# A change to a kernel

A Trainium2 kernel in raw Bass. Each change is traced through the code before it is run; then its result is given, and at the end why.

## The inputs

From the reference program:

~~~python
kernel_name = 'mk_decoder_postln_d1_seqx_r8_2e690f'
~~~

The reference program's inputs, by name, type and shape:

~~~text
x: float32 [16, 64, 512]
ctx_4096: float32 [16, 64, 512]
L0_xattn_Wq: float32 [1536, 512]
L0_xattn_Wk: float32 [384, 512]
L0_xattn_Wv: float32 [384, 512]
L0_xattn_Wo: float32 [512, 1536]
L0_ffn_w1q: float32 [1376, 128]
L0_ffn_a1: float32 [2, 512]
L0_ffn_b1: float32 [1376, 2]
L0_ffn_w3q: float32 [1376, 128]
L0_ffn_a3: float32 [2, 512]
L0_ffn_b3: float32 [1376, 2]
L0_ffn_w2q: float32 [512, 344]
L0_ffn_a2: float32 [2, 1376]
L0_ffn_b2: float32 [512, 2]
~~~

## The kernel

This version passes the check below. Parts that the changes do not touch are left out, as marked.

~~~python
from contextlib import ExitStack
import numpy as np
import concourse.bass as bass
from concourse import mybir
F32 = mybir.dt.float32
F32R = mybir.dt.float32r
I32 = mybir.dt.int32
ALU = mybir.AluOpType
ACT = mybir.ActivationFunctionType
AX = mybir.AxisListType
P = 128
B, S, D = 16, 64, 512
ROWS = B * S
NT = ROWS // P
HR = ROWS // 2
TH = NT // 2
KD = D // P
H, KV, HD = 16, 4, 96
G = H // KV
CH = G * HD // P
F = 1376
FQ = F // 4
FC = 3
FW = [128, 128, 96]
FQP = sum(FW)
NF = 4 * FC
# ... lines 27 to 32 left out
W = 512
# ... lines 34 to 53 left out
def decoder_layer(nc, xT, xN, ctxT, wqT, wkT, wvT, woT, w1T, w3T, w2T, a13, a2, bb, b2, fwd, inv, ctab, consts, out):
    ctx = ExitStack()
    with ctx:
        arena = ctx.enter_context(nc.sbuf_tensor("arena", [P, 212800 // 4], F32))
        base = nc.sbuf_base - 212800
        def at(name, offset, shape, dt=F32):
            return nc.alloc_sbuf_tensor_at(name, [P] + shape, dt, offset=base + offset)
        oROW, oSTG, oKC, oVB, oS, oU = 0, 16384, 24576, 57344, 81920, 114688
        rows = at("rows", oROW, [NT, D])
        stg = at("stg", oSTG, [4, W])
        KC = at("KC", oKC, [2, KV, ROWS])
# ... lines 65 to 67 left out
        X = at("X", oU, [KD, 2, HR])
# ... lines 69 to 81 left out
        WF = at("WF", oU + 83520, [4, D])
        CORR = at("CORR", oKC, [2, D + 8])
        REP = at("REP", oKC + 4160, [2, D + 8])
        E1 = at("E1", oKC + 8320, [2, D])
        E2 = at("E2", oKC + 12416, [D])
        TE = at("TE", oKC + 14464, [2, LAGS + 7])
# ... lines 88 to 100 stand in the diff
        A13S = at("A13S", oS + 27136, [KD, 96], F32R)
# ... lines 102 to 122 stand in the diff
        ngm = at("ngm", oC + 608, [2, 1])
        es6 = at("es6", oC + 640, [2, TOPK])
        ssum = at("ssum", oC + 704, [NT])
        rsum = at("rsum", oC + 736, [NT])
        nrs = at("nrs", oC + 768, [NT])
# ... lines 128 to 141 left out
        acc = [bank("acc0"), bank("acc1")]
        sc = [bank("sc0"), bank("sc1")]
        pt = [bank("pt0"), bank("pt1")]
        pv = [bank("pv0"), bank("pv1")]
        dftb = [sc[0], sc[1], pt[0], pt[1]]
        def sem(name):
            return ctx.enter_context(nc.semaphore(name))
        stage_in = [sem(f"stage_in{i}") for i in range(4)]
        hi_done, lo_done = sem("hi_done"), sem("lo_done")
        x_in = [sem("x_in0"), sem("x_in1")]
        rows_in, const_in, ctab_in = sem("rows_in"), sem("const_in"), sem("ctab_in")
        folded, xhi_done, xlo_done = sem("folded"), sem("xhi_done"), sem("xlo_done")
        dft_ps, x_copied, squared, odd_sum = sem("dft_ps"), sem("x_copied"), sem("squared"), sem("odd_sum")
        corr_ps, even_copied, corr_built, topped = sem("corr_ps"), sem("even_copied"), sem("corr_built"), sem("topped")
        lag_exps, lag_diff, wf_done = sem("lag_exps"), sem("lag_diff"), sem("wf_done")
        wt_ps, wthi_done, wtlo_done = sem("wt_ps"), sem("wthi_done"), sem("wtlo_done")
        wdft_ps, prods, ysum, yhi_done, ylo_done = sem("wdft_ps"), sem("prods"), sem("ysum"), sem("yhi_done"), sem("ylo_done")
        inv_ps, combined, normed_rows = sem("inv_ps"), sem("combined"), sem("normed_rows")
        x1_ps, x1hi_done, x1lo_done = sem("x1_ps"), sem("x1hi_done"), sem("x1lo_done")
# ... lines 161 to 167 stand in the diff
        othi_done, otlo_done = sem("othi_done"), sem("otlo_done")
        x2_ps, x2hi_done, x2lo_done, xft_done, xfhi_done, xflo_done = (
            sem("x2_ps"), sem("x2hi_done"), sem("x2lo_done"), sem("xft_done"), sem("xfhi_done"), sem("xflo_done"))
        ta_ps, tahi_done, talo_done = sem("ta_ps"), sem("tahi_done"), sem("talo_done")
        gu_ps, silu_done, h_done, hhi_done, hlo_done = (
            sem("gu_ps"), sem("silu_done"), sem("h_done"), sem("hhi_done"), sem("hlo_done"))
        fold_done, hfhi_done, hflo_done, a2_ps = sem("fold_done"), sem("hfhi_done"), sem("hflo_done"), sem("a2_ps")
        t2_ps, t2hi_done, t2lo_done = sem("t2_ps"), sem("t2hi_done"), sem("t2lo_done")
        w2_ps, w2_read, stored = sem("w2_ps"), sem("w2_read"), sem("stored")
        dch, pch = sem("dve_chain"), sem("pool_chain")
        def flat(t):
            return t.rearrange("p a b -> p (a b)")
        items = []
        index = {}
        def add(kind, n, src, hi, lo):
            index[(kind, n)] = len(items)
            items.append((kind, src, hi, lo))
        def add_flat(kind, dram, hi, lo, width, step=W):
            for n in range((width + step - 1) // step):
                a, b = n * step, min(width, (n + 1) * step)
                add(kind, n, dram[:, a:b], hi[:, a:b], lo[:, a:b])
        add_flat("fwd", flat(fwd), flat(DThi[:]), flat(DTlo[:]), KD * 256)
        add_flat("wk", flat(wkT), flat(WKhi[:]), flat(WKlo[:]), KD * KV * HD)
        for c in range(KD):
            add("cx0", c, ctxT[:, c, 0:HR], CXhi[:, c, :], CXlo[:, c, :])
        add_flat("wv", flat(wvT), flat(WVhi[:]), flat(WVlo[:]), KD * KV * HD)
        add_flat("inv", flat(inv), flat(IThi[:]), flat(ITlo[:]), KD * 256)
# ... lines 195 to 206 stand in the diff
                a, b = n * W, min(NW1, (n + 1) * W)
                add(f"w1{w}", n, dram[:, a:b], W1hi[:, w * NW1 + a:w * NW1 + b], W1lo[:, w * NW1 + a:w * NW1 + b])
# ... lines 209 to 222 stand in the diff
        groups += [("kc", 0, m) for m in range(CH)] + [("vc", 0, t) for t in range(TH)]
        groups += [("kc", 1, m) for m in range(CH)] + [("vc", 1, t) for t in range(TH)]
        groups += [("kx", 0, m) for m in range(CH)] + [("vx", 0, t) for t in range(TH)]
        groups += [("q", 0, m) for m in range(CH)]
# ... lines 227 to 239 stand in the diff
            act = g[0] in by_act
            return sum((x[0] in by_act) == act for x in groups[:gidx[g] + 1])
        def acc_bank(g):
            return acc[gidx[g] % 2]
        tuses = [("corr", t) for t in range(NT)] + [("wt", t) for t in range(TH)] + [("inv", t) for t in range(TH)]
# ... lines 245 to 254 left out
        def _(sp):
            def load(kind):
                for n in range(count[kind]):
                    i = index[(kind, n)]
                    if i >= 4:
                        sp.wait_ge(lo_done, i - 3)
                    src = items[i][1]
                    sp.dma_start(stg[0:src.shape[0], i % 4, 0:src.shape[1]], src).then_inc(stage_in[i % 4], 16)
# ... lines 263 to 273 left out
            def move_k(part, h):
                for m in range(CH):
                    kind = ("kx", "kc")[part]
                    sp.wait_ge(acc_act, evac_count((kind, h, m)))
                    sp.dma_start(KC[32 * m:32 * m + 32, part, 3, h * HR:(h + 1) * HR],
                                 KC[96:128, part, m, h * HR:(h + 1) * HR]).then_inc(k_moved, 16)
            def move_q(s, m):
                sp.wait_ge(acc_act, evac_count(("q", s, m)))
                sp.dma_start(QC[32 * m:32 * m + 32, s % 2, :, 3, :],
                             QC[96:128, s % 2, :, m, :]).then_inc(q_moved[s % 2], 16)
            move_k(1, 0)
            move_k(1, 1)
            load("wq0")
            move_k(0, 0)
            for m in range(CH):
# ... lines 289 to 318 stand in the diff
            sp.wait_ge(stored, 16 * NT)
        @block.tensor
        def _(_pe):
            pe = nc.tensor
            def mm3(o, lhs, rhs, first, last):
                pe.matmul(o, lhs[0], rhs[0], start=first, stop=False)
                pe.matmul(o, lhs[0], rhs[1], start=False, stop=False)
                return pe.matmul(o, lhs[1], rhs[0], start=False, stop=last)
            def spectrum(h, done):
                for m in range(4):
                    part, im = divmod(m, 2)
                    for k in range(2):
                        kk = 2 * part + k
                        ins = mm3(dftb[m][:], (DThi[:, kk, im * P:(im + 1) * P], DTlo[:, kk, im * P:(im + 1) * P]),
# ... lines 333 to 340 left out
            def correlate(t):
                h = t // TH
                ps = begin_tbank(("corr", t))
# ... lines 344 to 379 left out
            def begin_acc(g):
                n = gidx[g]
                if n >= 2:
                    prev = groups[n - 2]
                    pe.wait_ge(acc_act if prev[0] in by_act else acc_dve, evac_count(prev))
                return acc[n % 2]
            def keys(kind, h, m):
                ps = begin_acc((kind, h, m))
                ops = (CXhi, CXlo) if kind == "kc" else (Shi[:, h], Slo[:, h])
                for k in range(KD):
                    ins = mm3(ps[:], (WKhi[:, k, m * P:(m + 1) * P], WKlo[:, k, m * P:(m + 1) * P]),
                              (ops[0][:, k, :], ops[1][:, k, :]), k == 0, k == KD - 1)
                ins.then_inc(acc_full, 1)
            def values(kind, h, t):
                ps = begin_acc((kind, h, t))
                ops = (CXhi, CXlo) if kind == "vc" else (Shi[:, h], Slo[:, h])
                for k in range(KD):
                    ins = mm3(ps[:, 0:KV * HD], (ops[0][:, k, t * P:(t + 1) * P], ops[1][:, k, t * P:(t + 1) * P]),
                              (WVhi[:, k, :], WVlo[:, k, :]), k == 0, k == KD - 1)
                ins.then_inc(acc_full, 1)
            def queries(s, m):
                v, h = divmod(s, 2)
                ps = begin_acc(("q", s, m))
                pe.wait_ge(lo_done, last_item(f"wq{v}"))
                for k in range(KD):
# ... lines 405 to 418 stand in the diff
            spectrum(0, dft_ps)
            pe.wait_ge(xlo_done, 8)
            pe.wait_ge(squared, 4)
            pe.wait_ge(x_copied, 4)
# ... lines 423 to 427 left out
            pe.wait_ge(lo_done, last_item("cx0"))
# ... lines 429 to 461 left out
            def score(n):
# ... lines 463 to 471 left out
                for u in range(4):
# ... lines 473 to 475 left out
                    ins = pe.matmul(sc[n % 2][:, u * P:(u + 1) * P], q, KC[0:HD, :, v, b * S:(b + 1) * S],
                                    start=True, stop=True)
                ins.then_inc(scored, 1)
            def turn_probs(n):
# ... lines 480 to 482 left out
                for u in range(4):
                    ins = pe.transpose(pt[n % 2][:, u * P:(u + 1) * P], PX[:, n % 2, u, :], ident)
                ins.then_inc(pt_ps, 1)
            def attend(n):
# ... lines 487 to 489 left out
                if n == 0:
                    pe.wait_ge(x1lo_done, NT)
                    pe.wait_ge(acc_dve, evac_count(("vx", 1, TH - 1)))
                if n >= 2:
                    pe.wait_ge(ot_read, n - 1)
                for j in range(2):
                    b = 8 * h + 2 * i + j
# ... lines 497 to 547 stand in the diff
                ins.then_inc(a2_ps, 1)
            def down(t):
                h = t // TH
# ... lines 551 to 588 stand in the diff
            def hi(kind, wait=None):
                for n in range(count[kind]):
                    i = index[(kind, n)]
                    _, src, dst, _ = items[i]
                    act.wait_ge(stage_in[i % 4], 16 * (i // 4 + 1))
                    act.activation(dst, stg[0:src.shape[0], i % 4, 0:src.shape[1]], ACT.Copy).then_inc(hi_done, 1)
            def x_hi(h):
                for k in range(4):
                    act.wait_ge(folded, 4 * h + k + 1)
                    act.activation(Shi[:, h, k, :], FOLD[:, k, :], ACT.Copy).then_inc(xhi_done, 1)
# ... lines 599 to 694 left out
            def exp_scores(n):
                act.wait_ge(max_ready, n + 1)
                if n >= 2:
                    act.wait_ge(pt_ps, n - 1)
                for u in range(4):
                    ins = act.activation(PX[:, n % 2, u, :], sc[n % 2][:, u * P:(u + 1) * P], ACT.Exp,
# ... lines 701 to 744 stand in the diff
                    act.wait_ge(ta_ps, 1)
                act.activation(X2hi[:, :, (t % TH) * P:(t % TH + 1) * P],
# ... lines 747 to 795 stand in the diff
            chain = [0]
            def link(ins):
                chain[0] += 1
                ins.then_inc(pch, 1)
                pool.wait_ge(pch, chain[0])
            def lo(kind):
                for n in range(count[kind]):
# ... lines 803 to 810 stand in the diff
                    elif kind in ("bb", "b2"):
                        full = BS if kind == "bb" else B2S
                        a = n * W if kind == "bb" else 0
                        w = src.shape[1]
                        pool.tensor_tensor(full[32:64, a:a + w], raw[32:64, :], full[32:64, a:a + w],
                                           ALU.subtract).then_inc(lo_done, 1)
                    else:
                        w = 4 if kind == "a13" else 2
                        d = dhi.rearrange("p (a c) -> p a c", c=32)[:, :, w:2 * w]
                        r = raw.rearrange("p (a c) -> p a c", c=32)[:, :, w:2 * w]
                        pool.tensor_tensor(d, r, d, ALU.subtract).then_inc(lo_done, 1)
# ... lines 822 to 863 left out
            pool.wait_ge(acc_full, gidx[("vc", 0, TH - 1)] + 1)
# ... lines 865 to 868 left out
            product_sums(1)
            lo("wq0")
            lo("wo0")
            def normalise(n):
# ... lines 873 to 921 stand in the diff
            chain = [0]
            def link(ins):
                chain[0] += 1
                ins.then_inc(dch, 1)
# ... lines 926 to 933 left out
            def build_corr(t):
                ps = tbank(("corr", t))
# ... lines 936 to 998 left out
            def layernorm(n):
                t0 = (n % 2) * TH
                link(dve.tensor_scalar(ve[:], mv[:, t0:t0 + TH, 1], EPS, None, ALU.add))
                link(dve.tensor_scalar(y0[:].bitcast(I32), ve[:].bitcast(I32), -0.5, RSQRT_BITS, ALU.mult, ALU.add))
                for _ in range(3):
                    link(dve.tensor_tensor(y1[:], y0[:], y0[:], ALU.mult))
                    link(dve.tensor_tensor(y1[:], y1[:], ve[:], ALU.mult))
                    link(dve.tensor_scalar(y1[:], y1[:], -0.5, 1.5, ALU.mult, ALU.add))
                    link(dve.tensor_tensor(y0[:], y0[:], y1[:], ALU.mult))
                for j in range(TH):
                    t = t0 + j
                    dve.tensor_scalar(rows[:, t, :], rows[:, t, :], mv[:, t, 0:1], y0[:, j:j + 1],
                                      ALU.subtract, ALU.mult).then_inc(normed_rows, 1)
# ... lines 1012 to 1063 left out
            def row_max(n):
# ... lines 1065 to 1068 left out
                dve.tensor_scalar(nb[:, n % 2, :], mx[:, n % 2, :], -SCALE, None, ALU.mult).then_inc(max_ready, 1)
            def probs_out(n):
                dve.wait_ge(pt_ps, n + 1)
                if n >= 2:
                    dve.wait_ge(pv_ps, n - 1)
                dve.tensor_copy(PT[:, n % 2, :], pt[n % 2][:]).then_inc(pt_read, 1)
            def sum_recip(n):
                dve.wait_ge(exped, n + 1)
# ... lines 1077 to 1087 stand in the diff
                dve.tensor_tensor(r, acc_bank(("wo", s, t))[:], r, ALU.add).then_inc(acc_dve, 1)
# ... lines 1089 to 1161 stand in the diff
        return np_.ascontiguousarray(a.T.reshape(-1, P, a.shape[0]).transpose(1, 0, 2))
    x = np_.asarray(inp["x"]).reshape(ROWS, D)
    c = np_.asarray(inp["ctx_4096"]).reshape(ROWS, D)
    order = np_.concatenate([np_.concatenate([np_.arange(HD) + HD * m, 3 * HD + 32 * m + np_.arange(32)]) for m in range(CH)])
    wq = np_.asarray(inp["L0_xattn_Wq"]).reshape(KV, G * HD, D)[:, order]
    wk = np_.asarray(inp["L0_xattn_Wk"])[order]
    wv = np_.asarray(inp["L0_xattn_Wv"])
    wo = np_.asarray(inp["L0_xattn_Wo"]).T.reshape(KV, G * HD, D)[:, order]
# ... lines 1170 to 1180 left out
    w2 = np_.asarray(inp["L0_ffn_w2q"])
# ... lines 1182 to 1184 left out
    a1, a3, a2 = (np_.asarray(inp["L0_ffn_" + n]) for n in ("a1", "a3", "a2"))
# ... lines 1186 to 1216 left out
def kernel(**inputs):
# ... lines 1218 to 1221 left out
    for name, a in _kernel_inputs(np, inputs).items():
        a = np.ascontiguousarray(a)
        arrays[f"in_{name}"] = a
        args.append(nc.dram_tensor(f"in_{name}", a.shape, mybir.dt.from_np(a.dtype), kind="ExternalInput").ap())
    args.append(nc.dram_tensor("out_rows", (ROWS, D), F32, kind="ExternalOutput").ap())
# ... lines 1227 to 1229 left out
~~~

## The check

Each version is built for the chip and then run in the instruction-level simulator with its race detector on. The run must end, and the outputs must be finite and agree with the reference within bounds. A version can fail by a data race, a semaphore race, a deadlock, NaN or inf, wrong values, a read of memory that it has not written, or a refusal by the build. The simulator fills memory that was never written with NaN and refuses most reads of bytes that still belong to an earlier tile. The race detector takes semaphore waits and drains, with what follows from them, as order. Queue order serves between TensorE's matmuls and transposes, except in the row-tile case below; on another engine it does not order a compute instruction's write after an earlier compute instruction's read, whatever the distance. It also counts as data races, when nothing orders them, two engines on one PSUM bank and 32-partition quadrant, reads included; two matmuls from different row tiles of one tiling mode into one bank and quadrant; and two Pool instructions in which different Q7 cores both read or both write the same 16 partitions, the cores being counted from each operand's start partition. A wait on an engine's compute instruction covers its earlier compute instructions. Most reads of SBUF or PSUM bytes last written under another tensor's name are refused, padding included.

## Change 1, to the kernel above

~~~diff
--- before.py
+++ after.py
@@ -88,13 +88,13 @@
         QC = at("QC", oU, [2, 8, G, S])
         WQhi = at("WQhi", oU + 16384, [KD, G * HD], F32R)
         WQlo = at("WQlo", oU + 22528, [KD, G * HD], F32R)
-        WOhi = at("WOhi", oU + 28672, [CH, D], F32R)
-        WOlo = at("WOlo", oU + 34816, [CH, D], F32R)
-        OTF = at("OTF", oU + 40960, [2, G, HR])
-        OThi = at("OThi", oU + 57344, [2, CH, HR], F32R)
-        OTlo = at("OTlo", oU + 69632, [2, CH, HR], F32R)
-        PX = at("PX", oU + 81920, [2, 4, P])
-        PT = at("PT", oU + 86016, [2, W])
+        WOhi = at("WOhi", oU + 28672, [2, CH, D], F32R)
+        WOlo = at("WOlo", oU + 40960, [2, CH, D], F32R)
+        OTF = at("OTF", oU + 53248, [4, G, P])
+        OThi = at("OThi", oU + 61440, [4, CH, P], F32R)
+        OTlo = at("OTlo", oU + 67584, [4, CH, P], F32R)
+        PX = at("PX", oU + 73728, [2, 4, P])
+        PT = at("PT", oU + 77824, [2, W])
         W1hi = at("W1hi", oS, [2 * 4 * FQP], F32R)
         W1lo = at("W1lo", oS + 11264, [2 * 4 * FQP], F32R)
         A2S = at("A2S", oS + 22528, [NF, 96], F32R)
@@ -102,21 +102,21 @@
         B2S = at("B2S", oS + 28672, [D], F32R)
         BS = at("BS", oU + 16384, [2 * 4 * FQP], F32R)
         W2hi = at("W2hi", oU + 28672, [FC, D], F32R)
-        W2lo = at("W2lo", oU + 34816, [FC, D], F32R)
+        W2lo = at("W2lo", oU + 40960, [FC, D], F32R)
         X2hi = at("X2hi", oKC, [KD, HR], F32R)
         X2lo = at("X2lo", oKC + 8192, [KD, HR], F32R)
-        XFhi = at("XFhi", oKC + 16384, [HR], F32R)
-        XFlo = at("XFlo", oKC + 18432, [HR], F32R)
-        TS = at("TS", oKC + 20480, [HR], F32R)
-        T2S = at("T2S", oKC + 22528, [HR], F32R)
-        SG = at("SG", oKC + 24576, [2, HR])
-        HF = at("HF", oKC + 28672, [2, HR])
+        XFhi = at("XFhi", oKC + 16384, [2, HR], F32R)
+        XFlo = at("XFlo", oKC + 20480, [2, HR], F32R)
+        TS = at("TS", oKC + 24576, [2, HR], F32R)
+        T2S = at("T2S", oKC + 28672, [2, HR], F32R)
         Hb = at("Hb", oVB, [4, HR])
         HShi = at("HShi", oVB + 8192, [2, HR], F32R)
         HSlo = at("HSlo", oVB + 12288, [2, HR], F32R)
         XFt = at("XFt", oVB + 16384, [2, P])
-        HFhi = at("HFhi", oU, [FC, HR], F32R)
-        HFlo = at("HFlo", oU + 6144, [FC, HR], F32R)
+        HFhi = at("HFhi", oU, [2, FC, HR], F32R)
+        HFlo = at("HFlo", oU + 53248, [2, FC, HR], F32R)
+        SG = at("SG", oU + 81920, [2, HR])
+        HF = at("HF", oU + 86016, [2, HR])
         oC = oU + 91712
         cst = at("cst", oC, [P + 1])
         T8 = at("T8", oC + 544, [2, 8])
@@ -161,7 +161,7 @@
         acc_full, acc_act, acc_dve = sem("acc_full"), sem("acc_act"), sem("acc_dve")
         k_moved = sem("k_moved")
         q_moved = [sem("q_moved0"), sem("q_moved1")]
-        o_moved = [sem("o_moved0"), sem("o_moved1")]
+        o_moved = [sem(f"o_moved{i}") for i in range(4)]
         scored, max_ready, exped, recips, p_normed = (
             sem("scored"), sem("max_ready"), sem("exped"), sem("recips"), sem("p_normed"))
         pt_ps, pt_read, pv_ps, ot_read = sem("pt_ps"), sem("pt_read"), sem("pv_ps"), sem("ot_read")
@@ -195,12 +195,10 @@
         for c in range(KD):
             add("cx1", c, ctxT[:, c, HR:ROWS], CXhi[:, c, :], CXlo[:, c, :])
         add_flat("wq0", flat(wqT[0]), flat(WQhi[:]), flat(WQlo[:]), KD * G * HD)
-        add_flat("wo0", flat(woT[0]), flat(WOhi[:]), flat(WOlo[:]), CH * D)
-        for v in range(1, KV + 1):
-            if v < KV:
-                add_flat(f"wq{v}", flat(wqT[v]), flat(WQhi[:]), flat(WQlo[:]), KD * G * HD)
-            if v >= 2:
-                add_flat(f"wo{v - 1}", flat(woT[v - 1]), flat(WOhi[:]), flat(WOlo[:]), CH * D)
+        add_flat("wo0", flat(woT[0]), flat(WOhi[:, 0]), flat(WOlo[:, 0]), CH * D)
+        for v in range(1, KV):
+            add_flat(f"wq{v}", flat(wqT[v]), flat(WQhi[:]), flat(WQlo[:]), KD * G * HD)
+            add_flat(f"wo{v}", flat(woT[v]), flat(WOhi[:, v % 2]), flat(WOlo[:, v % 2]), CH * D)
         NW1 = 4 * FQP
         for w, dram in ((0, w1T), (1, w3T)):
             for n in range(3):
@@ -209,14 +207,18 @@
         add("a13", 0, flat(a13), flat(A13S[:]), None)
         for n in range(3):
             add("a2", n, flat(a2[:, 4 * n:4 * n + 4]), flat(A2S[:, 4 * n:4 * n + 4]), None)
+        add_flat("w2", flat(w2T), flat(W2hi[:]), flat(W2lo[:]), FC * D)
         add("b2", 0, b2, B2S[0:96], None)
         for n in range(6):
             a, b = n * W, min(2 * NW1, (n + 1) * W)
             add("bb", n, bb[:, a:b], BS[0:96, a:b], None)
-        add_flat("w2", flat(w2T), flat(W2hi[:]), flat(W2lo[:]), FC * D)
+        TURN_AT = {2: 4, 4: 5, 6: 6, 8: 7}
+        LORA_AT = 10
+        DOWN_AT = {NF + 4: 0, NF + 6: 1, NF + 8: 2, NF + 10: 3}
         count = {}
         for kind, n in index:
             count[kind] = count.get(kind, 0) + 1
+        FFN_AT = {28: ["w10"], 29: ["w11"], 30: ["a13", "a2"], 31: ["w2"], 32: ["b2", "bb"]}
         def last_item(kind):
             return index[(kind, count[kind] - 1)] + 1
         groups = []
@@ -227,13 +229,15 @@
         groups += [("kx", 1, m) for m in range(CH)] + [("vx", 1, t) for t in range(TH)]
         NS = 2 * KV
         NQ = NS * 4
-        WOLAG = 6
-        for it in range(NQ + WOLAG):
+        def projected(it):
+            s, i = divmod(it, 4)
+            quads = [[4 * s - 3, 4 * s - 2], [4 * s - 1], [], [4 * s]][i]
+            return [n for n in quads if 0 <= n < NQ]
+        for it in range(NQ + 2):
             s, i = divmod(it, 4)
             if i >= 1 and s + 1 < NS:
                 groups.append(("q", s + 1, i - 1))
-            if it >= WOLAG:
-                groups.append(("wo",) + divmod(it - WOLAG, 4))
+            groups += [("wo",) + divmod(n, 4) for n in projected(it)]
         gidx = {g: n for n, g in enumerate(groups)}
         by_act = {"kc", "kx", "q"}
         def evac_count(g):
@@ -289,30 +293,21 @@
                 move_q(0, m)
             load("wo0")
             move_k(0, 1)
-            for it in range(NQ + WOLAG):
+            for it in range(NQ + 1):
                 s, i = divmod(it, 4)
                 if i == 2 and s % 2 == 0 and s // 2 + 1 < KV:
                     load(f"wq{s // 2 + 1}")
-                if i == 1 and s % 2 == 1 and 1 <= s // 2 < KV:
-                    load(f"wo{s // 2}")
+                if i == 0 and s % 2 == 1 and s // 2 + 1 < KV:
+                    load(f"wo{s // 2 + 1}")
                 if i >= 1 and s + 1 < NS:
                     move_q(s + 1, i - 1)
-                if i == 1 and 1 <= s <= NS:
-                    sp.wait_ge(ot_read, 4 * s)
+                if it >= 1:
+                    n = it - 1
+                    sp.wait_ge(ot_read, n + 1)
                     for c in range(CH):
-                        sp.dma_start(OTF[96:128, (s - 1) % 2, c, :],
-                                     OTF[32 * c:32 * c + 32, (s - 1) % 2, 3, :]).then_inc(o_moved[(s - 1) % 2], 16)
-                if it == 31:
-                    load("w10")
-                if it == 32:
-                    load("w11")
-                if it == 33:
-                    load("a13")
-                    load("a2")
-                    load("b2")
-                if it == 34:
-                    load("bb")
-            load("w2")
+                        sp.dma_start(OTF[96:128, n % 4, c, :], OTF[32 * c:32 * c + 32, n % 4, 3, :]).then_inc(o_moved[n % 4], 16)
+                for kind in FFN_AT.get(it, ()):
+                    load(kind)
             for t in range(NT):
                 sp.wait_ge(normed_rows, 2 * NT + t + 1)
                 sp.dma_start(out[t * P:(t + 1) * P, :], rows[:, t, :]).then_inc(stored, 16)
@@ -405,14 +400,15 @@
                     ins = mm3(ps[:], (WQhi[:, k, m * P:(m + 1) * P], WQlo[:, k, m * P:(m + 1) * P]),
                               (Shi[:, h, k, :], Slo[:, h, k, :]), k == 0, k == KD - 1)
                 ins.then_inc(acc_full, 1)
-            def project_out(s, t):
+            def project_out(n):
+                s, t = divmod(n, 4)
                 v = s // 2
                 ps = begin_acc(("wo", s, t))
                 pe.wait_ge(lo_done, last_item(f"wo{v}"))
-                pe.wait_ge(otlo_done, s + 1)
+                pe.wait_ge(otlo_done, n + 1)
                 for c in range(CH):
-                    ins = mm3(ps[:], (OThi[:, s % 2, c, t * P:(t + 1) * P], OTlo[:, s % 2, c, t * P:(t + 1) * P]),
-                              (WOhi[:, c, :], WOlo[:, c, :]), c == 0, c == CH - 1)
+                    ins = mm3(ps[:], (OThi[:, n % 4, c, :], OTlo[:, n % 4, c, :]),
+                              (WOhi[:, v % 2, c, :], WOlo[:, v % 2, c, :]), c == 0, c == CH - 1)
                 ins.then_inc(acc_full, 1)
             pe.wait_ge(lo_done, last_item("fwd"))
             pe.wait_ge(xlo_done, 4)
@@ -497,51 +493,58 @@
                     ins = pe.matmul(pv[n % 2][0:HD, j * 256:(j + 1) * 256], VB[:, b, v * HD:(v + 1) * HD],
                                     PT[:, n % 2, j * 256:(j + 1) * 256], start=True, stop=True)
                 ins.then_inc(pv_ps, 1)
-            for it in range(NQ + WOLAG):
+            for it in range(NQ + 2):
                 s, i = divmod(it, 4)
+                wo = projected(it)
                 if it < NQ:
                     score(it)
                 if 1 <= it <= NQ:
                     turn_probs(it - 1)
                 if i >= 1 and s + 1 < NS:
                     queries(s + 1, i - 1)
+                elif wo:
+                    project_out(wo.pop(0))
                 if 1 <= it <= NQ:
                     attend(it - 1)
-                if it >= WOLAG:
-                    project_out(*divmod(it - WOLAG, 4))
+                for n in wo:
+                    project_out(n)
             def turn_rows2(t):
-                n = t
-                if n >= 2:
-                    pe.wait_ge(x2lo_done, n - 1)
-                    pe.wait_ge(xft_done, n - 1)
-                else:
-                    pe.wait_ge(acc_dve, evac_count(groups[-1]))
-                if t == TH:
-                    pe.wait_ge(w2_read, 0) if False else None
+                if t >= 2:
+                    pe.wait_ge(x2lo_done, t - 1)
+                    pe.wait_ge(xft_done, t - 1)
                 pe.wait_ge(normed_rows, NT + t + 1)
                 for k in range(KD):
                     ins = pe.transpose(pv[t % 2][:, k * P:(k + 1) * P], rows[:, t, k * P:(k + 1) * P], ident)
                 ins.then_inc(x2_ps, 1)
             def lora_down(h):
+                if h == 0:
+                    pe.wait_ge(acc_dve, evac_count(groups[-1]))
+                    pe.wait_ge(acc_dve, evac_count(groups[-2]))
                 pe.wait_ge(x2lo_done, TH * (h + 1))
                 for k in range(KD):
                     pe.matmul(acc[0][0:96, :], A13S[:, k, :], X2hi[:, k, :], start=k == 0, stop=False)
                     ins = pe.matmul(acc[0][0:96, :], A13S[:, k, :], X2lo[:, k, :], start=False, stop=k == KD - 1)
                 ins.then_inc(ta_ps, 1)
-            def gate_up(h, n):
+            def gate_up(g):
+                h, n = divmod(g, NF)
                 c, q = divmod(n, 4)
-                g = h * NF + n
                 m = FW[c]
+                if n == 0:
+                    pe.wait_ge(xflo_done, TH * (h + 1))
                 if g >= 2:
                     pe.wait_ge(h_done, g - 1)
                 for w, ps in ((0, sc[g % 2]), (1, pt[g % 2])):
                     o = w * NW1 + q * FQP + c * P
-                    mm3(ps[0:m, :], (W1hi[:, o:o + m], W1lo[:, o:o + m]), (XFhi[:], XFlo[:]), True, False)
-                    ins = pe.matmul(ps[0:m, :], BS[0:96, o:o + m], TS[0:96, :], start=False, stop=True)
+                    mm3(ps[0:m, :], (W1hi[:, o:o + m], W1lo[:, o:o + m]), (XFhi[:, h, :], XFlo[:, h, :]), True, False)
+                    if n == 0 and w == 0:
+                        pe.wait_ge(talo_done, h + 1)
+                    ins = pe.matmul(ps[0:m, :], BS[0:96, o:o + m], TS[0:96, h, :], start=False, stop=True)
                 ins.then_inc(gu_ps, 1)
-            def lora2_down(h, n):
+            def lora2_down(g):
+                h, n = divmod(g, NF)
                 m = FW[n // 4]
-                g = h * NF + n
+                if h == 1 and n == 0:
+                    pe.wait_ge(t2lo_done, 1)
                 pe.wait_ge(hlo_done, g + 1)
                 pe.matmul(acc[1][0:96, :], A2S[0:m, n, :], HShi[0:m, g % 2, :], start=n == 0, stop=False)
                 ins = pe.matmul(acc[1][0:96, :], A2S[0:m, n, :], HSlo[0:m, g % 2, :], start=False, stop=n == NF - 1)
@@ -551,38 +554,37 @@
                 if t % TH == 0:
                     pe.wait_ge(lo_done, last_item("w2"))
                     pe.wait_ge(hflo_done, FC * (h + 1))
-                    pe.wait_ge(t2lo_done, h + 1)
-                if t % TH < 2:
-                    pe.wait_ge(x2lo_done, min(NT, TH * (h + 2)))
-                    pe.wait_ge(xft_done, min(NT, TH * (h + 2)))
-                if t >= 2:
+                if t < 2:
+                    pe.wait_ge(x2lo_done, NT)
+                    pe.wait_ge(xft_done, NT)
+                else:
                     pe.wait_ge(w2_read, t - 1)
                 ps = pv[t % 2]
                 cols = slice((t % TH) * P, (t % TH + 1) * P)
                 for c in range(FC):
                     m = FW[c]
-                    mm3(ps[:], (HFhi[0:m, c, cols], HFlo[0:m, c, cols]), (W2hi[0:m, c, :], W2lo[0:m, c, :]), c == 0, False)
-                pe.matmul(ps[:], T2S[0:96, cols], B2S[0:96, :], start=False, stop=True).then_inc(w2_ps, 1)
+                    mm3(ps[:], (HFhi[0:m, h, c, cols], HFlo[0:m, h, c, cols]), (W2hi[0:m, c, :], W2lo[0:m, c, :]), c == 0, False)
+                if t % TH == 0:
+                    pe.wait_ge(t2lo_done, h + 1)
+                pe.matmul(ps[:], T2S[0:96, h, cols], B2S[0:96, :], start=False, stop=True).then_inc(w2_ps, 1)
             pe.wait_ge(lo_done, last_item("bb"))
             pe.wait_ge(ot_read, NQ)
             for t in range(TH):
                 turn_rows2(t)
-            for h in range(2):
-                lora_down(h)
-                pe.wait_ge(talo_done, h + 1)
-                pe.wait_ge(xflo_done, TH * (h + 1))
-                for n in range(NF + 2):
-                    if n < NF:
-                        gate_up(h, n)
-                    if n >= 2:
-                        if h == 1 and n == 2:
-                            pe.wait_ge(t2lo_done, 1)
-                        lora2_down(h, n - 2)
-                if h == 0:
-                    for t in range(TH, NT):
-                        turn_rows2(t)
-                for t in range(TH):
-                    down(h * TH + t)
+            lora_down(0)
+            for g in range(2 * NF + 2):
+                if g < 2 * NF:
+                    gate_up(g)
+                if g >= 2:
+                    lora2_down(g - 2)
+                if g in TURN_AT:
+                    turn_rows2(TURN_AT[g])
+                if g == LORA_AT:
+                    lora_down(1)
+                if g in DOWN_AT:
+                    down(DOWN_AT[g])
+            for t in range(TH, NT):
+                down(t)
         @block.scalar
         def _(_act):
             act = nc.scalar
@@ -701,44 +703,39 @@
                                          bias=nb[:, n % 2, u:u + 1], scale=SCALE, accum_out=sm[:, n % 2, u:u + 1])
                 ins.then_inc(exped, 1)
             def output_out(n):
-                s, i = divmod(n, 4)
                 act.wait_ge(pv_ps, n + 1)
-                if i == 0 and s >= 2:
-                    act.wait_ge(otlo_done, s - 1)
-                act.activation(OTF[0:HD, s % 2, :, 2 * i * S:(2 * i + 2) * S].rearrange("p g (b r) -> p b g r", r=S),
+                if n >= 4:
+                    act.wait_ge(otlo_done, n - 3)
+                act.activation(OTF[0:HD, n % 4, :, :].rearrange("p g (b r) -> p b g r", r=S),
                                pv[n % 2][0:HD, :].rearrange("p (b g r) -> p b g r", g=G, r=S), ACT.Copy).then_inc(ot_read, 1)
-            def output_hi(s):
-                act.wait_ge(o_moved[s % 2], 48 * (s // 2 + 1))
-                if s >= 2:
-                    act.wait_ge(acc_full, gidx[("wo", s - 2, TH - 1)] + 1)
-                act.activation(OThi[:, s % 2], OTF[:, s % 2, 0:CH], ACT.Copy).then_inc(othi_done, 1)
-            for it in range(NQ + WOLAG):
+            def output_hi(n):
+                act.wait_ge(o_moved[n % 4], 48 * (n // 4 + 1))
+                if n >= 4:
+                    act.wait_ge(acc_full, gidx[("wo",) + divmod(n - 4, 4)] + 1)
+                act.activation(OThi[:, n % 4], OTF[:, n % 4, 0:CH], ACT.Copy).then_inc(othi_done, 1)
+            for it in range(NQ + 2):
                 s, i = divmod(it, 4)
+                if it < NQ:
+                    exp_scores(it)
                 if i == 0 and s % 2 == 1 and s // 2 + 1 < KV:
                     act.wait_ge(acc_full, gidx[("q", s, CH - 1)] + 1)
                     hi(f"wq{s // 2 + 1}")
-                if it < NQ:
-                    exp_scores(it)
-                if i == 2 and s % 2 == 1 and 1 <= s // 2 < KV:
-                    act.wait_ge(acc_full, gidx[("wo", s - 2, TH - 1)] + 1)
-                    hi(f"wo{s // 2}")
-                if i == 2 and 1 <= s <= NS:
-                    output_hi(s - 1)
+                if it >= 2:
+                    output_hi(it - 2)
                 if i >= 1 and s + 1 < NS:
                     queries_out(s + 1, i - 1)
                 if 1 <= it <= NQ:
                     output_out(it - 1)
-                if it == 31:
+                if i == 2 and s % 2 == 1 and s // 2 + 1 < KV:
+                    v = s // 2 + 1
+                    if v >= 2:
+                        act.wait_ge(acc_full, gidx[("wo", 2 * (v - 2) + 1, TH - 1)] + 1)
+                    hi(f"wo{v}")
+                if it == 28:
                     act.wait_ge(acc_full, gidx[("q", NS - 1, CH - 1)] + 1)
-                    hi("w10")
-                if it == 32:
-                    hi("w11")
-                if it == 33:
-                    hi("a13")
-                    hi("a2")
-                    hi("b2")
-                if it == 34:
-                    hi("bb")
+                    act.wait_ge(acc_full, gidx[("wo", 2 * (KV - 2) + 1, TH - 1)] + 1)
+                for kind in FFN_AT.get(it, ()):
+                    hi(kind)
             def rows2_hi(t):
                 act.wait_ge(x2_ps, t + 1)
                 if t == TH:
@@ -747,49 +744,48 @@
                                pv[t % 2][:].rearrange("p (k r) -> p k r", k=KD), ACT.Copy).then_inc(x2hi_done, 1)
             def fold_hi(t):
                 act.wait_ge(xft_done, t + 1)
-                if t == TH:
-                    act.wait_ge(gu_ps, NF)
-                act.activation(XFhi[:, (t % TH) * P:(t % TH + 1) * P], XFt[:, t % 2, :], ACT.Copy).then_inc(xfhi_done, 1)
+                act.activation(XFhi[:, t // TH, (t % TH) * P:(t % TH + 1) * P], XFt[:, t % 2, :], ACT.Copy).then_inc(xfhi_done, 1)
+            def lora_out(h):
+                act.wait_ge(ta_ps, h + 1)
+                act.activation(TS[0:96, h, :], acc[0][0:96, :], ACT.Copy, scale=0.5).then_inc(tahi_done, 1)
+            def lora2_out(h):
+                act.wait_ge(a2_ps, NF * (h + 1))
+                act.activation(T2S[0:96, h, :], acc[1][0:96, :], ACT.Copy, scale=0.5).then_inc(t2hi_done, 1)
             act.wait_ge(acc_full, len(groups))
             act.wait_ge(scored, NQ)
-            hi("w2")
-            for t in range(TH):
-                rows2_hi(t)
-                fold_hi(t)
-            for h in range(2):
-                act.wait_ge(ta_ps, h + 1)
-                if h == 1:
-                    act.wait_ge(gu_ps, NF)
-                act.activation(TS[0:96, :], acc[0][0:96, :], ACT.Copy, scale=0.5).then_inc(tahi_done, 1)
-                for n in range(NF + 1):
-                    g = h * NF + n
-                    if n < NF:
-                        m = FW[n // 4]
-                        act.wait_ge(gu_ps, g + 1)
-                        if g >= 2:
-                            act.wait_ge(h_done, g - 1)
-                        act.activation(SG[0:m, g % 2, :], sc[g % 2][0:m, :], ACT.Silu).then_inc(silu_done, 1)
-                    if n >= 1:
-                        m = FW[(n - 1) // 4]
-                        g -= 1
-                        act.wait_ge(h_done, g + 1)
-                        if g >= 2:
-                            act.wait_ge(a2_ps, g - 1)
-                        act.activation(HShi[0:m, g % 2, :], Hb[0:m, g % 4, :], ACT.Copy).then_inc(hhi_done, 1)
-                    if n >= 4 and n % 4 == 0 or n == NF:
-                        c = n // 4 - 1
-                        act.wait_ge(fold_done, h * NF + n)
-                        if h == 1:
-                            act.wait_ge(w2_ps, TH)
-                        act.activation(HFhi[0:FW[c], c, :], HF[0:FW[c], (h * FC + c) % 2, :], ACT.Copy).then_inc(hfhi_done, 1)
-                if h == 0:
-                    for t in range(TH, NT):
-                        rows2_hi(t)
-                        fold_hi(t)
-                act.wait_ge(a2_ps, NF * (h + 1))
-                if h == 1:
-                    act.wait_ge(w2_ps, TH)
-                act.activation(T2S[0:96, :], acc[1][0:96, :], ACT.Copy, scale=0.5).then_inc(t2hi_done, 1)
+            for t in range(TH + 1):
+                if t < TH:
+                    rows2_hi(t)
+                if t >= 1:
+                    fold_hi(t - 1)
+            lora_out(0)
+            for g in range(2 * NF + 1):
+                if g < 2 * NF:
+                    m = FW[(g % NF) // 4]
+                    act.wait_ge(gu_ps, g + 1)
+                    if g >= 2:
+                        act.wait_ge(h_done, g - 1)
+                    act.activation(SG[0:m, g % 2, :], sc[g % 2][0:m, :], ACT.Silu).then_inc(silu_done, 1)
+                if g >= 1:
+                    p = g - 1
+                    m = FW[(p % NF) // 4]
+                    act.wait_ge(h_done, p + 1)
+                    if p >= 2:
+                        act.wait_ge(a2_ps, p - 1)
+                    act.activation(HShi[0:m, p % 2, :], Hb[0:m, p % 4, :], ACT.Copy).then_inc(hhi_done, 1)
+                if g >= 4 and g % 4 == 1 or g == 2 * NF:
+                    j = (g - 1) // 4 - (g != 2 * NF)
+                    m = FW[j % FC]
+                    act.wait_ge(fold_done, 4 * (j + 1))
+                    act.activation(HFhi[0:m, j // FC, j % FC, :], HF[0:m, j % 2, :], ACT.Copy).then_inc(hfhi_done, 1)
+                if g in TURN_AT:
+                    rows2_hi(TURN_AT[g])
+                    fold_hi(TURN_AT[g])
+                if g == LORA_AT:
+                    lora_out(1)
+                if g == NF + 1:
+                    lora2_out(0)
+            lora2_out(1)
         @block.gpsimd
         def _(_pool):
             pool = nc.gpsimd
@@ -803,8 +799,9 @@
                     i = index[(kind, n)]
                     _, src, dhi, dlo = items[i]
                     pool.wait_ge(hi_done, i + 1)
-                    if kind in ("b2", "bb", "w2"):
+                    if kind in ("b2", "bb"):
                         pool.wait_ge(lo_done, i)
+                        pool.wait_ge(p_normed, NQ)
                     raw = stg[:, i % 4, 0:src.shape[1]]
                     if dlo is not None:
                         pool.tensor_tensor(dlo, raw, dhi, ALU.subtract).then_inc(lo_done, 1)
@@ -873,49 +870,36 @@
                 pool.wait_ge(recips, n + 1)
                 pool.tensor_tensor(PX[:, n % 2], PX[:, n % 2], rc[:, n % 2, :].unsqueeze(2).to_broadcast([P, 4, P]),
                                    ALU.mult).then_inc(p_normed, 1)
-            for it in range(NQ + WOLAG):
+            for it in range(NQ + 2):
                 s, i = divmod(it, 4)
+                if it < NQ:
+                    normalise(it)
                 if i == 0 and s % 2 == 1 and s // 2 + 1 < KV:
                     lo(f"wq{s // 2 + 1}")
-                if it < NQ:
-                    normalise(it)
-                if i == 2 and s % 2 == 1 and 1 <= s // 2 < KV:
-                    lo(f"wo{s // 2}")
-                if it == 31:
-                    lo("w10")
-                if it == 32:
-                    lo("w11")
-                if it == 33:
-                    lo("a13")
-                    lo("a2")
-                    lo("b2")
-                if it == 34:
-                    lo("bb")
-            lo("w2")
+                if i == 2 and s % 2 == 1 and s // 2 + 1 < KV:
+                    lo(f"wo{s // 2 + 1}")
+                for kind in FFN_AT.get(it, ()):
+                    lo(kind)
             def fold_lo(t):
                 pool.wait_ge(xfhi_done, t + 1)
-                cols = slice((t % TH) * P, (t % TH + 1) * P)
-                pool.tensor_tensor(XFlo[:, cols], XFt[:, t % 2, :], XFhi[:, cols], ALU.subtract).then_inc(xflo_done, 1)
+                h, cols = t // TH, slice((t % TH) * P, (t % TH + 1) * P)
+                pool.tensor_tensor(XFlo[:, h, cols], XFt[:, t % 2, :], XFhi[:, h, cols], ALU.subtract).then_inc(xflo_done, 1)
+            pool.wait_ge(lo_done, last_item("bb"))
             for t in range(TH):
                 fold_lo(t)
-            for h in range(2):
-                for n in range(NF):
-                    c, q = divmod(n, 4)
-                    g = h * NF + n
-                    m = FW[c]
+            for g in range(2 * NF):
+                j, q = divmod(g, 4)
+                m = FW[j % FC]
+                if q >= 1:
                     pool.wait_ge(h_done, g + 1)
-                    dst = HF[0:m, (h * FC + c) % 2, :]
-                    if g >= 1:
-                        pool.wait_ge(fold_done, g)
-                    if q == 0:
-                        if h * FC + c >= 2:
-                            pool.wait_ge(hflo_done, h * FC + c - 1)
-                        pool.tensor_copy(dst, Hb[0:m, g % 4, :]).then_inc(fold_done, 1)
-                    else:
-                        pool.tensor_tensor(dst, dst, Hb[0:m, g % 4, :], ALU.add).then_inc(fold_done, 1)
-                if h == 0:
-                    for t in range(TH, NT):
-                        fold_lo(t)
+                    dst = HF[0:m, j % 2, :]
+                    if q == 1 and j >= 2:
+                        pool.wait_ge(hflo_done, j - 1)
+                    pool.wait_ge(fold_done, g if q > 1 else g - 1)
+                    prev = dst if q > 1 else Hb[0:m, (g - 1) % 4, :]
+                    pool.tensor_tensor(dst, prev, Hb[0:m, g % 4, :], ALU.add).then_inc(fold_done, 1 if q > 1 else 2)
+                if g in TURN_AT:
+                    fold_lo(TURN_AT[g])
         @block.vector
         def _(_dve):
             dve = nc.vector
@@ -1077,11 +1061,12 @@
                 if n >= 2:
                     dve.wait_ge(p_normed, n - 1)
                 dve.reciprocal(rc[:, n % 2, :], sm[:, n % 2, :]).then_inc(recips, 1)
-            def output_lo(s):
-                dve.wait_ge(othi_done, s + 1)
-                dve.tensor_tensor(OTlo[:, s % 2], OTF[:, s % 2, 0:CH], OThi[:, s % 2].bitcast(F32),
+            def output_lo(n):
+                dve.wait_ge(othi_done, n + 1)
+                dve.tensor_tensor(OTlo[:, n % 4], OTF[:, n % 4, 0:CH], OThi[:, n % 4].bitcast(F32),
                                   ALU.subtract).then_inc(otlo_done, 1)
-            def add_out(s, t):
+            def add_out(n):
+                s, t = divmod(n, 4)
                 h = s % 2
                 dve.wait_ge(acc_full, gidx[("wo", s, t)] + 1)
                 r = rows[:, h * TH + t, :]
@@ -1089,73 +1074,78 @@
                 if s >= NS - 2:
                     dve.wait_ge(acc_dve, evac_count(("wo", s, t)))
                     stats(h * TH + t)
-            for it in range(NQ + WOLAG):
-                s, i = divmod(it, 4)
+            for it in range(NQ + 2):
                 if it < NQ:
                     row_max(it)
                 if 1 <= it <= NQ:
                     probs_out(it - 1)
                 if it < NQ:
                     sum_recip(it)
-                if i == 2 and 1 <= s <= NS:
-                    output_lo(s - 1)
-                if it >= WOLAG:
-                    add_out(*divmod(it - WOLAG, 4))
-                if it == NQ + 4:
+                if it >= 2:
+                    output_lo(it - 2)
+                for n in projected(it):
+                    add_out(n)
+                if it == NQ - 2:
                     layernorm(2)
             def rows2_lo(t):
                 cols = slice((t % TH) * P, (t % TH + 1) * P)
+                ps = pv[t % 2][:]
                 dve.wait_ge(x2hi_done, t + 1)
-                ps = pv[t % 2][:].rearrange("p (k r) -> p k r", k=KD)
-                dve.tensor_tensor(X2lo[:, :, cols], ps, X2hi[:, :, cols].bitcast(F32), ALU.subtract).then_inc(x2lo_done, 1)
                 if t >= 2:
                     dve.wait_ge(xflo_done, t - 1)
-                dve.tensor_reduce(XFt[:, t % 2, :], pv[t % 2][:].rearrange("p (k r) -> p r k", k=KD),
-                                  AX.X, ALU.add).then_inc(xft_done, 1)
+                dve.tensor_reduce(XFt[:, t % 2, :], ps.rearrange("p (k r) -> p r k", k=KD), AX.X, ALU.add).then_inc(xft_done, 1)
+                dve.tensor_tensor(X2lo[:, :, cols], ps.rearrange("p (k r) -> p k r", k=KD), X2hi[:, :, cols].bitcast(F32),
+                                  ALU.subtract).then_inc(x2lo_done, 1)
             def add_down(t):
                 dve.wait_ge(w2_ps, t + 1)
                 r = rows[:, t, :]
                 dve.tensor_tensor(r, pv[t % 2][:], r, ALU.add).then_inc(w2_read, 1)
                 dve.wait_ge(w2_read, t + 1)
                 stats(t)
+            def lora_lo(h):
+                dve.wait_ge(tahi_done, h + 1)
+                dve.scalar_tensor_tensor(out=TS[64:96, h, :], in0=acc[0][64:96, :], scalar=0.5, in1=TS[64:96, h, :].bitcast(F32),
+                                         op0=ALU.mult, op1=ALU.subtract).then_inc(talo_done, 1)
+            def lora2_lo(h):
+                dve.wait_ge(t2hi_done, h + 1)
+                dve.scalar_tensor_tensor(out=T2S[64:96, h, :], in0=acc[1][64:96, :], scalar=0.5, in1=T2S[64:96, h, :].bitcast(F32),
+                                         op0=ALU.mult, op1=ALU.subtract).then_inc(t2lo_done, 1)
             for t in range(TH):
                 rows2_lo(t)
-            for h in range(2):
-                dve.wait_ge(tahi_done, h + 1)
-                dve.scalar_tensor_tensor(out=TS[64:96, :], in0=acc[0][64:96, :], scalar=0.5,
-                                         in1=TS[64:96, :].bitcast(F32), op0=ALU.mult, op1=ALU.subtract).then_inc(talo_done, 1)
-                if h == 0:
-                    layernorm(3)
-                for n in range(NF + 1):
-                    g = h * NF + n
-                    if n < NF:
-                        m = FW[n // 4]
-                        dve.wait_ge(silu_done, g + 1)
-                        if g >= 4:
-                            dve.wait_ge(fold_done, g - 3)
-                            dve.wait_ge(hlo_done, g - 3)
-                        dve.tensor_tensor(Hb[0:m, g % 4, :], pt[g % 2][0:m, :], SG[0:m, g % 2, :], ALU.mult).then_inc(h_done, 1)
-                    if n >= 1:
-                        m = FW[(n - 1) // 4]
-                        g -= 1
-                        dve.wait_ge(hhi_done, g + 1)
-                        dve.tensor_tensor(HSlo[0:m, g % 2, :], Hb[0:m, g % 4, :], HShi[0:m, g % 2, :].bitcast(F32),
-                                          ALU.subtract).then_inc(hlo_done, 1)
-                    if n >= 4 and n % 4 == 0:
-                        c = n // 4 - 1
-                        dve.wait_ge(hfhi_done, h * FC + c + 1)
-                        dve.tensor_tensor(HFlo[0:FW[c], c, :], HF[0:FW[c], (h * FC + c) % 2, :],
-                                          HFhi[0:FW[c], c, :].bitcast(F32), ALU.subtract).then_inc(hflo_done, 1)
-                if h == 0:
-                    for t in range(TH, NT):
-                        rows2_lo(t)
-                dve.wait_ge(t2hi_done, h + 1)
-                dve.scalar_tensor_tensor(out=T2S[64:96, :], in0=acc[1][64:96, :], scalar=0.5,
-                                         in1=T2S[64:96, :].bitcast(F32), op0=ALU.mult, op1=ALU.subtract).then_inc(t2lo_done, 1)
-                if h == 1:
-                    layernorm(4)
-                for t in range(TH):
-                    add_down(h * TH + t)
+            lora_lo(0)
+            layernorm(3)
+            for g in range(2 * NF + 1):
+                if g < 2 * NF:
+                    m = FW[(g % NF) // 4]
+                    dve.wait_ge(silu_done, g + 1)
+                    if g >= 4:
+                        dve.wait_ge(fold_done, g - 3)
+                        dve.wait_ge(hlo_done, g - 3)
+                    dve.tensor_tensor(Hb[0:m, g % 4, :], pt[g % 2][0:m, :], SG[0:m, g % 2, :], ALU.mult).then_inc(h_done, 1)
+                if g >= 1:
+                    p = g - 1
+                    m = FW[(p % NF) // 4]
+                    dve.wait_ge(hhi_done, p + 1)
+                    dve.tensor_tensor(HSlo[0:m, p % 2, :], Hb[0:m, p % 4, :], HShi[0:m, p % 2, :].bitcast(F32),
+                                      ALU.subtract).then_inc(hlo_done, 1)
+                if g >= 4 and g % 4 == 1 or g == 2 * NF:
+                    j = (g - 1) // 4 - (g != 2 * NF)
+                    m = FW[j % FC]
+                    dve.wait_ge(hfhi_done, j + 1)
+                    dve.tensor_tensor(HFlo[0:m, j // FC, j % FC, :], HF[0:m, j % 2, :],
+                                      HFhi[0:m, j // FC, j % FC, :].bitcast(F32), ALU.subtract).then_inc(hflo_done, 1)
+                if g in TURN_AT:
+                    rows2_lo(TURN_AT[g])
+                if g == LORA_AT:
+                    lora_lo(1)
+                if g == NF + 1:
+                    lora2_lo(0)
+                if g in DOWN_AT:
+                    add_down(DOWN_AT[g])
+            lora2_lo(1)
+            layernorm(4)
+            for t in range(TH, NT):
+                add_down(t)
             layernorm(5)
 def _kernel_inputs(np_, inp):
     def t3(a):
~~~

### Trace

1. The diff, hunk by hunk.
- WOhi/WOlo gain two slots. OTF/OThi/OTlo become four slots of 128 columns, and PX/PT move down to oU+73728 and oU+77824.
- W2lo moves. XFhi, XFlo, TS, T2S, HFhi and HFlo get a half index. SG and HF move to oU+81920 and oU+86016.
- `o_moved` becomes four semaphores.
- Items: wo(v) goes to slot v%2, and w2 goes before b2 and bb. New tables: TURN_AT, LORA_AT, DOWN_AT, FFN_AT.
- Groups: `projected(it)` replaces the lag of 6.
- SP, PE, ACT, Pool and DVE: output handled per quad n, one FFN loop over g = 0..24 (PE to 25, Pool to 23), and fold sums starting at q == 1.

2. Layout in bytes from oU.
- QC 0–16384, WQ to 28672, WOhi 28672–40960, WOlo to 53248, OTF (4·4·128·4 = 8192) to 61440.
- OThi (6144) to 67584, OTlo to 73728, PX to 77824, PT to 81920, SG to 86016, HF to 90112. oC starts at 91712.
- HFhi 0–12288 lies on QC. HFlo 53248–65536 lies on OTF and part of OThi. W2hi and W2lo lie on slot 0 of WO.
- T2S ends at oKC+32768 = oVB.

No live pair overlaps by size. WOlo slot 0 now covers oU+40960, whose earlier tenants are left out. wo0 is loaded only after `move_q(0, m)`, hence after the q(0) evacuations. PX is first written after `scored`, with vx(1) ahead of score(0) in PE's program order. The printed lines show no conflict.

3. Does `projected` cover each quad once, in both orders? it=3: [0]; it=4: [1,2]; it=5: [3]; it=7: [4]; it=31: [28]; it=32: [29,30]; it=33: [31]. At i=0 PE issues the popped one, attends, then issues the second. At i=3 with queries it issues q first, then wo. That is the order of `groups`, so `gidx` and the bank parity agree.

4. Can the output chain stall? Quad 30 is projected at it=32. SP moves it at its it=31 after `ot_read` 31. ACT runs `output_hi(30)` and DVE `output_lo(30)` at it=32, before `add_out`. Quad 29 stands before attend(31) on PE, but its otlo comes from DVE it=31, whose own `add_out(28)` needs only project_out(28), issued before attend(30). For banks, wo5 waits on q(2,2) and q(3,0) waits on wo5, drained at DVE it=8. No cycle.

5. OTF slot reuse. `output_out(n)` waits `otlo_done` n-3, so quad n-4 has been read by DVE, by ACT (othi) and by the DMAs (`o_moved` 48·k). OThi(n) waits `acc_full` of wo n-4, and OTlo follows othi. On one `o_moved` semaphore, quad n+4's DMAs wait `ot_read` n+5, which implies that the wait on n has passed. No early count can meet it.

6. WO slots. hi("wo2") at it=14 waits for (1,3), quad 7, the last reader of wo0. wo3 at it=22 waits for quad 15. At it=28 the wait is on (5,3), quad 23, the last reader of slot 0, so w2 at it=31 is safe. The q(7,2) wait frees Shi/Slo for W1 and WQ for BS. SP loads, ACT hi and Pool lo follow the item order w10, w11, a13, a2, w2, b2, bb. SP at it=28..32 does its o_moved DMAs first, and ACT issues that `output_out` before its hi calls.

7. Pool cores: b2/bb run from start partition 32, so their cores differ from those of the 0-based instructions. Is `normalise(31)` open beside them? `pool.wait_ge(p_normed, NQ)` and `lo_done, i` close it before, and `lo_done, last_item("bb")` before `fold_lo` closes it after.

8. Second LayerNorm turns. layernorm(2) at it=30 needs quads 24–27, added at it=27, 28, 28, 29. turn_rows2(0) lost its acc_dve wait; pv is free by `ot_read` NQ, and the acc waits moved into `lora_down(0)` for both banks. XFt(2) waits `xflo_done` 1; ACT folds 0 after rows2_hi(1), which needs no earlier fold. The swapped reduce and subtract both follow x2hi, and PE waits both counters before reusing pv. DVE's y0 is rewritten only after a linked wait, which covers the earlier reads.

9. FFN fold counts. g=1 waits 0 and adds 2; g=2 waits 2; g=3 waits 3, giving 4. g=5 waits 4, giving 6. Could DVE overwrite Hb slot 0 at g=4 early? It waits `fold_done` 1, reachable only by the +2 of g=1, which read slots 0 and 1. g=5 needs 2, and g=8 needs 5, which the step to 6 gives after slot 0 is read. `hlo_done` covers the HShi/HSlo readers.

10. HF and its split: g = 5, 9, 13, 17, 21 give j = 0..4; g=24 gives 23//4 = 5. ACT waits `fold_done` 4(j+1), the last being 24. Pool rewrites HF at q == 1 after `hflo_done` j-1. HFhi on QC follows `scored` NQ. HFlo on OThi follows DVE's wait for the last wo group.

11. Turns inside the loop. PE g=2 turns tile 4, with `normed_rows` 13 from layernorm(3), issued before the DVE loop. ACT's first rewrite of X2hi is under `if t == TH`, whose wait is partly left out; the shown neighbouring line is `act.wait_ge(ta_ps, 1)`. DVE g=6 needs `xflo_done` 5, from Pool g=2. Pool g=4 skips to fold_lo(5), which ACT g=4 feeds. Tile 7 ends at g=8, lora_down(1) is at g=10, and gate_up(12) waits `xflo_done` 8 and `talo_done` 2. acc[0] was released by `talo_done` 1 at gate_up(0).

12. LoRA 2 and down. lora2_down(11) issues at PE g=13. ACT and DVE drain acc[1] at their g=13, and lora2_down(12) at g=14 waits `t2lo_done` 1. down(0) at g=16 waits hflo 3, from DVE g=13. down(2) at g=20 waits w2_read 1. down(4) waits hflo 6, from DVE g=24, and t2lo 2, from DVE after its loop, then `add_down(4)`. layernorm(4) and (5) give `normed_rows` 20 and 24, as SP expects. sc/pt reuse stays behind `h_done` g-1.

13. Operands: OTF's rearranged output is [96,2,4,64] and matches pv's. The WO slot flattens as [P,3,512]. Pool touches only SBUF, and DVE's two-SBUF-input operations start on equal partitions.

14. Weighing: no fault is found. The riskiest access is DVE's overwrite of Hb under the double increment, closed by `dve.wait_ge(fold_done, g - 3)`. What is left is the unseen early tenants of the moved WOlo, PX and SG ranges. The forecast is a pass.

Verdict before the run: it passes the check (chance of passing: 84 in 100).

### Result

The version passed the check.

## Why change 1 passed

A near version failed with a data race:

~~~text
PsumBankConflict: PSUM bank conflict (core 0): DVE READ(pv0) and the earlier Activation READ(pv0) both use PSUM bank 6, partitions 0-31, and nothing orders them: the earlier instruction is Activation instruction #371 and engine DVE is only synchronized with Activation instructions through #370.
Prior Instruction I-3637 : ACT Activation wait:S[x2_ps]>=1 out=[dt.float32r@X2hi_93_set:[[2048, 128], [512, 4], [1, 128]]] in=[dt.float32@pv0_set:[[512, 128], [1, 512]], 0, 1, 0] func=ActivationFunctionType.Copy  update:S[x2hi_done]++1
[cut]
~~~

From that version to this one:

~~~diff
--- before.py
+++ after.py
@@ -754,7 +754,9 @@
             act.wait_ge(acc_full, len(groups))
             act.wait_ge(scored, NQ)
-            for t in range(TH):
-                rows2_hi(t)
-                fold_hi(t)
+            for t in range(TH + 1):
+                if t < TH:
+                    rows2_hi(t)
+                if t >= 1:
+                    fold_hi(t - 1)
             lora_out(0)
             for g in range(2 * NF + 1):
@@ -1089,9 +1091,8 @@
                 cols = slice((t % TH) * P, (t % TH + 1) * P)
                 ps = pv[t % 2][:]
-                dve.wait_ge(x2_ps, t + 1)
+                dve.wait_ge(x2hi_done, t + 1)
                 if t >= 2:
                     dve.wait_ge(xflo_done, t - 1)
                 dve.tensor_reduce(XFt[:, t % 2, :], ps.rearrange("p (k r) -> p r k", k=KD), AX.X, ALU.add).then_inc(xft_done, 1)
-                dve.wait_ge(x2hi_done, t + 1)
                 dve.tensor_tensor(X2lo[:, :, cols], ps.rearrange("p (k r) -> p k r", k=KD), X2hi[:, :, cols].bitcast(F32),
                                   ALU.subtract).then_inc(x2lo_done, 1)
~~~

The easiest place to break is PSUM bank pv, which ACT and DVE both read in the second LayerNorm turn. `rows2_hi` copies `pv[t % 2]` into X2hi. `rows2_lo` reads the same bank twice, and this change moves the reduce into XFt ahead of the subtract. The subtract always had to follow X2hi, but the reduce does not use X2hi, so only the bank needs that order.

The line that keeps it right is `dve.wait_ge(x2hi_done, t + 1)`, placed before both reads. ACT's copy increments `x2hi_done`, so it has finished by then.

For tile 0, the one in the message, the near version waited only for `x2_ps` before the reduce. That shows that PE has filled the bank, not that ACT has left it. Its message names that pair: DVE READ(pv0) and Activation READ(pv0), bank 6, with ACT instruction I-3637 waiting on `x2_ps` >= 1.

The deciding rule is in the stated check and in the Trainium skill's PSUM page: two engines on one bank and 32-partition quadrant conflict, reads included. The page measured the error and wrong read data on trn2 for ScalarE and VectorE reads that overlapped, so the hazard is real there; this kernel was not run on a chip. The new ACT order of `fold_hi` does not separate these reads.

The trace in hindsight. The forecast was right. Step 8 decided it: "The swapped reduce and subtract both follow x2hi" is the order that the near version lacked, though the step does not name the bank rule behind it. Step 14 ranked the Hb reuse as riskiest; its count in step 9 recomputes correctly.

Step 11 is false in "whose wait is partly left out": the body under `if t == TH` is printed whole and is `act.wait_ge(ta_ps, 1)`.

Steps 2 and 14 left open the early tenants, not all of them printed, of the moved WOlo, PX and SG ranges. The pass settles that doubt for the simulator.

To carry over. When a change moves or swaps reads of a PSUM tile that two engines read, check that, of each two such reads, the later one waits for the other engine's access to that bank and quadrant, not only for the matmul or transpose that filled it.
